# A change to a kernel

A Trainium2 kernel in raw Bass. Each change is traced through the code before it is run; then its result is given, and at the end why.

## The inputs

From the reference program:

~~~python
kernel_name = 'mk_lm_tower_d1_tok_ids768_r4_ab4a9c'
~~~

The reference program's inputs, by name, type and shape:

~~~text
x: int32 [128, 128]
L0_tok_W: float32 [192, 8000]
L0_attn_w_qkv: float32 [192, 576]
L0_attn_b_qkv: float32 [576]
L0_attn_w_out: float32 [192, 192]
L0_attn_b_out: float32 [192]
L0_ffn_ln1_g: float32 [192]
L0_ffn_ln1_b: float32 [192]
L0_ffn_in_w: float32 [576, 192]
L0_ffn_in_b: float32 [576]
L0_ffn_out_w: float32 [192, 192]
L0_ffn_out_b: float32 [192]
L0_ffn_mlp_w1: float32 [192, 768]
L0_ffn_mlp_b1: float32 [768]
L0_ffn_mlp_w2: float32 [768, 192]
L0_ffn_mlp_b2: float32 [192]
L0_ffn_ln2_g: float32 [192]
L0_ffn_ln2_b: float32 [192]
L0_ffn_gate_w: float32 [4, 192]
L0_ffn_gate_b: float32 [4]
L0_ffn_exp_w1: float32 [4, 192, 768]
L0_ffn_exp_b1: float32 [4, 768]
L0_ffn_exp_w2: float32 [4, 768, 192]
L0_ffn_exp_b2: float32 [4, 192]
~~~

## The kernel

This version passes the check below. Parts that the changes do not touch are left out, as marked.

~~~python
import concourse.bass as bass
from concourse import mybir
from contextlib import ExitStack
F32 = mybir.dt.float32
F32R = mybir.dt.float32r
I32 = mybir.dt.int32
ALU = mybir.AluOpType
ACT = mybir.ActivationFunctionType
AX = mybir.AxisListType
P = 128
E = 192
EB = E - P
EW = P + 2 * EB
H = 12
D = E // H
HID = 768
MH = HID // P
NEXP = 4
NB = 1 + NEXP
T = 4
N = T * P
QH = 4
UPL = T * H // QH
VW = D + 1
LAG = 3
EPS = 1e-5
SCALE = float(D) ** -0.5
UP = NB * MH
DN = NB * T
def merged_order():
    order = "FAFFAFFAFAFAFAFAFAFAAFAFAAFAFAFAFFFFFFFAFAFAFAFAFFAFFAFFAFAFAFAFFAFFAFFAFAFAFAFAFFFAFFFAFAAFAFAFAFAAAAAAAAAAAAA"
    n_a, n_f = order.count("A"), order.count("F")
    order += "A" * (ATT_STEPS - n_a) + "F" * (FFN_STEPS - n_f)
    assert order.count("A") == ATT_STEPS and order.count("F") == FFN_STEPS
    return order
ATT_STEPS = 2 * (5 + T + UPL + LAG + 3)
GATE_PARTS = 3
FFN_STEPS = 4 + GATE_PARTS + NB * (MH + T)
def tower(nc, x_ids, W, qkv_w, qkv_b, out_w, out_b, ln1_g, ln1_b, mlp_w1, mlp_b1, mlp_w2, mlp_b2,
# ... lines 40 to 43 left out
    with ctx:
        def sb(name, shape, dt=F32):
            return ctx.enter_context(nc.sbuf_tensor(name, shape, dt))
        per_group = {}
        names = {}
        def sem(name, count=0):
            s = ctx.enter_context(nc.semaphore(name))
            per_group[name] = count
            names[id(s)] = name
            return s
        names = {}
        def count(s, g, n):
            return g * per_group[names[id(s)]] + n
        def any_yet(s, g, n):
            return not isinstance(g, int) or count(s, g, n) > 0
        def apart(eng, g):
            if not isinstance(g, int):
                eng.sem_inc(unused, 1)
        bank = [ctx.enter_context(nc.psum_tensor(f"bank{i}", [P, 512], F32)) for i in range(8)]
        U, DB, A = bank[0:2], bank[2:4], bank[4:8]
        class Wide:
            def __init__(self, name, cols):
                self.cols = cols
                self.hi = sb(name + "_hi", [P, cols], F32R)
                self.lo = sb(name + "_lo", [P, cols], F32R)
                self.tail = sb(name + "_tail", [P, cols], F32R)
        wqkv = [Wide(f"wqkv{L}", 3 * E) for L in range(2)]
        wout = [Wide(f"wout{L}", E) for L in range(2)]
        w1 = [Wide(f"w1_{b}", HID) for b in range(NB)]
        wgate = Wide("wgate", NEXP)
        w2 = [sb(f"w2_{b}", [P, MH, E]) for b in range(NB)]
        qkb = [sb(f"qkb{L}", [P, 4]) for L in range(2)]
        b1 = sb("b1", [P, NB, MH])
        vb = [sb(f"vb{L}", [P, E]) for L in range(2)]
        ob = [sb(f"ob{L}", [P, E]) for L in range(2)]
        mb2 = sb("mb2", [P, E])
        gb = sb("gb", [P, NEXP])
        eb2 = sb("eb2", [64, NEXP, E], F32R)
        ones = sb("ones", [64, P], F32R)
        g1c = sb("g1c", [P, 2])
# ... lines 84 to 86 left out
        ident = sb("ident", [P, P])
        hmask = sb("hmask", [P, QH])
        before = sb("before", [P, NEXP, NEXP])
        mhalf = sb("mhalf", [P, T])
        idx = sb("idx", [P, T], I32)
        keep = sb("keep", [P, T])
        r0 = sb("r0", [P, T, EW])
        r1 = sb("r1", [P, T, E])
        nx = sb("nx", [P, T, EW])
        xa = [sb(f"xa{i}", [P, N], F32R) for i in range(4)]
        qk = sb("qk", [P, 4, N])
        km = sb("km", [P, 2, QH, P])
        km2 = sb("km2", [EB, QH, P])
        prob = sb("prob", [P, 2, QH, P])
        probt = sb("probt", [P, QH, P])
        val = sb("val", [P, T, H, VW])
        mx = sb("mx", [P, 2, QH])
        rinv = sb("rinv", [P, 2, QH])
        a_bn = sb("a_bn", [P, T, 6])
        a_mv = sb("a_mv", [P, T, 2])
        a_ve = sb("a_ve", [P, T])
        a_rs = sb("a_rs", [P, T])
        xf = sb("xf", [P, T, E])
        fa = [sb(f"fa{i}", [P, N], F32R) for i in range(4)]
        n3 = sb("n3", [P, T, EW])
        hid = sb("hid", [P, 2, MH, N])
        f_bn = sb("f_bn", [P, T, 6])
        f_mv = sb("f_mv", [P, T, 2])
        f_ve = sb("f_ve", [P, T])
        f_rs = sb("f_rs", [P, T])
        lg = sb("lg", [P, T, NEXP])
        gt = sb("gt", [P, T, NEXP, NEXP])
        eq = sb("eq", [P, T, NEXP, NEXP])
        sel = sb("sel", [P, T, NEXP])
        lmx = sb("lmx", [P, T])
        ldx = sb("ldx", [P, T, NEXP])
        lex = sb("lex", [P, T, NEXP])
        lsm = sb("lsm", [P, T])
        lri = sb("lri", [P, T])
        comb = sb("comb", [P, T, NEXP])
        unused = sem("unused")
        small_in = sem("small_in")
# ... lines 129 to 162 left out
        pt_done = sem("pt_done", 2 * UPL)
        pt_out = sem("pt_out", 2 * UPL)
        pv_done = sem("pv_done", 2 * UPL)
        rinv_ready = sem("rinv_ready", 2 * UPL)
        ctx_done = sem("ctx_done", 2 * UPL)
# ... lines 168 to 171 left out
        f_tr = sem("f_tr", 4)
        f_hi = sem("f_hi", 4)
        f_lo = sem("f_lo", 4)
        up_done = sem("up_done", UP)
        gelu_done = sem("gelu_done", UP)
        dn_done = sem("dn_done", DN)
        dn_out = sem("dn_out", DN)
# ... lines 179 to 185 left out
        gate_done = sem("gate_done", 1)
        lg_ready = sem("lg_ready", 1)
        GATE_STEPS = 10
# ... lines 189 to 195 left out
        def wide_pieces(w, src, gain=None, job=None):
            pieces.append(("head", w, src, gain, job))
            pieces.append(("tail", w, src, gain, job))
# ... lines 199 to 206 left out
        QK_COLS = [(0, P), (P, EB), (E, P), (E + P, EB)]
# ... lines 208 to 210 left out
        def _(sp):
            def small(dst, src):
                sp.dma_start(dst, src).then_inc(small_in, 16)
            sp.wait_ge(const_ready, 1)
            for L in range(2):
# ... lines 216 to 246 left out
            def load_idx(g):
                if any_yet(emb_in, g, 0):
                    sp.wait_ge(emb_in, count(emb_in, g, 0))
                if any_yet(keep_ready, g, 0):
                    sp.wait_ge(keep_ready, count(keep_ready, g, 0))
                sp.dma_start(idx[:, :], x_ids[:, bass.ds(g * T, T)]).then_inc(idx_in, 16)
            def store(g):
                for t in range(T):
                    sp.wait_ge(dn_out, count(dn_out, g, DN - T + t + 1))
                    sp.dma_start(out[bass.ds(g * T + t, 1), :, :].rearrange("s p n -> p (s n)"),
                                 xf[:, t, :]).then_inc(out_written, 16)
            load_idx(0)
            load_idx(1)
# ... lines 260 to 265 left out
        def count_in(i):
            return sum(32 if pieces[j][0] == "tail" else 16 for j in range(i % 2, i + 1, 2))
        def drive(eng, attention, feed_forward):
            order = merged_order()
            for _ in attention(0):
                pass
            def both(g_att, g_ffn):
                a, f = attention(g_att), feed_forward(g_ffn)
                for c in order:
                    next(a if c == "A" else f)
                for rest in (a, f):
                    assert next(rest, None) is None
            both(1, 0)
            with eng.Fori(2, groups) as g:
                both(g, g - 1)
            for _ in feed_forward(groups - 1):
                pass
        @block.gpsimd
        def _(pool):
            step = [0]
            def const(ins, wait_too=True):
                ins.then_inc(const_step, 1)
                step[0] += 1
                if wait_too:
                    pool.wait_ge(const_step, step[0])
# ... lines 291 to 310 left out
            def rstd(g, stats, mv, ve, ve_sem, rs, rs_sem, n, last_use, last_n):
                if any_yet(stats, g, n):
                    pool.wait_ge(stats, count(stats, g, n))
                apart(pool, g)
                pool.tensor_scalar(ve[:, :], mv[:, :, 1], EPS, None, ALU.add).then_inc(ve_sem, 1)
                if any_yet(ve_sem, g, n):
                    pool.wait_ge(ve_sem, count(ve_sem, g, n))
                if any_yet(last_use, g, last_n):
                    pool.wait_ge(last_use, count(last_use, g, last_n))
                pool.tensor_tensor(out=rs[:, :], in0=ve[:, :], in1=mhalf[:, :], op=ALU.pow).then_inc(rs_sem, 1)
            def key_mask(g, L, t, rest):
                rows = slice(0, EB if rest else P)
                pool.wait_ge(qk_out, count(qk_out, g, 4 * L + (4 if rest else 3)))
                if any_yet(s_done, g, UPL * L + (3 * t if rest else 3 * t - 4)):
                    pool.wait_ge(s_done, count(s_done, g, UPL * L + (3 * t if rest else 3 * t - 4)))
                pool.tensor_tensor(
                    out=km2[:, :, :] if rest else km[:, t % 2, :, :],
                    in0=qk[rows, 3 if rest else 2, t * P:(t + 1) * P].unsqueeze(1).to_broadcast([rows.stop, QH, P]),
                    in1=hmask[rows, :].unsqueeze(2).to_broadcast([rows.stop, QH, P]),
                    op=ALU.mult).then_inc(km_ready, 1)
            def attention(g):
                for L in range(2):
                    if L == 0:
# ... lines 334 to 336 left out
                        if any_yet(f_tr, g, -2):
                            pool.wait_ge(f_tr, count(f_tr, g, -2))
                        apart(pool, g)
                        for t in range(T):
# ... lines 341 to 363 left out
                    for s in range(UPL + LAG):
                        if s < UPL - 3 and s % 3 != 1:
                            key_mask(g, L, s // 3 + 1, s % 3 == 2)
                        yield
                    yield
                    yield
                    if L == 1:
                        pool.wait_ge(res_done, count(res_done, g, 8))
                        apart(pool, g)
                        pool.tensor_copy(r0[:, :, E:EW], r0[:, :, P:E]).then_inc(r0_dup, 1)
                    yield
            def feed_forward(g):
                pool.wait_ge(res_done, count(res_done, g, 8))
                if any_yet(out_written, g, 0):
                    pool.wait_ge(out_written, count(out_written, g, 0))
                pool.tensor_tensor(out=xf[:, :, :], in0=r0[:, :, 0:E],
                                   in1=mb2[:, :].unsqueeze(1).to_broadcast([P, T, E]), op=ALU.add).then_inc(handoff, 1)
                yield
                for b in range(NB):
                    for m in range(MH):
                        yield
                        if b == 1 and m < GATE_PARTS:
                            yield
                    for t in range(T):
                        yield
                    if b == 0:
                        rstd(g, f_stats_ready, f_mv, f_ve, f_ve_ready, f_rs, f_rstd_ready, 1, n3_ready, 0)
                        yield
                        pool.wait_ge(n3_ready, count(n3_ready, g, 1))
                        apart(pool, g)
                        pool.tensor_copy(n3[:, :, E:EW], n3[:, :, P:E]).then_inc(n3_dup, 1)
                        pool.tensor_tensor(out=xf[:, :, :], in0=xf[:, :, :], in1=r1[:, :, :],
                                           op=ALU.add).then_inc(acc_init, 1)
                        yield
                        yield
            drive(pool, attention, feed_forward)
        @block.scalar
        def _(act):
            def attention(g):
                for L in range(2):
                    for _ in range(3):
                        yield
                    for i in range(2):
                        act.wait_ge(att_tr, count(att_tr, g, 4 * L + i + 1))
                        if any_yet(op_done, g, 4 * L):
                            act.wait_ge(op_done, count(op_done, g, 4 * L))
                        act.activation(xa[2 * i][:, :], A[i][:, :], ACT.Copy).then_inc(att_hi, 1)
                    yield
                    if any_yet(s_done, g, UPL * L):
                        act.wait_ge(s_done, count(s_done, g, UPL * L))
                    if any_yet(km_ready, g, 2 * T * L):
                        act.wait_ge(km_ready, count(km_ready, g, 2 * T * L))
                    for c, bk in enumerate((2, 3, 0, 1)):
                        m = QK_COLS[c][1]
                        act.wait_ge(qk_done, count(qk_done, g, 4 * L + c + 1))
                        act.activation(qk[0:m, c, :], A[bk][0:m, :], ACT.Identity,
                                       bias=qkb[L][0:m, c:c + 1]).then_inc(qk_out, 1)
                    yield
                    for t in range(T):
                        yield
                    for s in range(UPL + LAG):
                        if 2 <= s < UPL + 2:
                            n = UPL * L + s - 2
                            act.wait_ge(pt_done, count(pt_done, g, n + 1))
                            if any_yet(pv_done, g, n):
                                act.wait_ge(pv_done, count(pv_done, g, n))
                            act.activation(probt[:, :, :].rearrange("p h q -> p (h q)"), A[2 + s % 2][:, :],
                                           ACT.Copy).then_inc(pt_out, 1)
                        if s < UPL:
                            act.wait_ge(less_max, count(less_max, g, UPL * L + s + 1))
                            act.activation(prob[:, s % 2, :, :], prob[:, s % 2, :, :], ACT.Exp,
                                           scale=SCALE).then_inc(exp_done, 1)
                        yield
                    for i in range(2):
                        act.wait_ge(att_tr, count(att_tr, g, 4 * L + i + 3))
                        act.wait_ge(v_done, count(v_done, g, 4 * L + 4))
                        act.activation(xa[2 * i][:, :], A[i][:, :], ACT.Copy).then_inc(att_hi, 1)
                    yield
                    yield
                    yield
            def feed_forward(g):
                def high(first):
                    for i in range(2):
                        act.wait_ge(f_tr, count(f_tr, g, first + i + 1))
                        if any_yet(up_done, g, MH if first else 0):
                            act.wait_ge(up_done, count(up_done, g, MH if first else 0))
                        if any_yet(gate_done, g, 0):
                            act.wait_ge(gate_done, count(gate_done, g, 0))
                        act.activation(fa[2 * i][:, :], DB[i][:, :], ACT.Copy).then_inc(f_hi, 1)
                high(0)
                yield
                for b in range(NB):
                    for m in range(MH):
                        u = MH * b + m
                        act.wait_ge(up_done, count(up_done, g, u + 1))
                        if any_yet(dn_done, g, T * max(b - 1, 0)):
                            act.wait_ge(dn_done, count(dn_done, g, T * max(b - 1, 0)))
                        act.activation(hid[:, b % 2, m, :], U[u % 2][:, :], ACT.Gelu,
                                       bias=b1[:, b, m:m + 1]).then_inc(gelu_done, 1)
                        yield
                        if b == 1 and m < GATE_PARTS:
                            if m == 1:
                                act.wait_ge(gate_step, count(gate_step, g, 7))
                                if any_yet(comb_ready, g, 0):
                                    act.wait_ge(comb_ready, count(comb_ready, g, 0))
                                act.activation(lex[:, :, :], ldx[:, :, :], ACT.Exp).then_inc(gate_exp, 1)
                            yield
                    for t in range(T):
                        yield
                    if b == 0:
                        yield
                        yield
                        high(2)
                        yield
            act.wait_ge(ready, 1)
            drive(act, attention, feed_forward)
        @block.vector
        def _(dve):
# ... lines 482 to 484 left out
            def link(ins):
                bstep[0] += 1
                ins.then_inc(bias_step, 1)
                dve.wait_ge(bias_step, bstep[0])
# ... lines 489 to 507 left out
            for half in range(2):
                src = U[half]
                ex = src[:, 0:NEXP * MH].rearrange("p (e m) -> p e m", e=NEXP)
                link(dve.tensor_tensor(out=b1[:, 1:NB, :], in0=ex, in1=b1[:, 1:NB, :], op=ALU.add))
                for c, (c0, m) in enumerate(QK_COLS):
                    link(dve.tensor_tensor(out=qkb[1][0:m, c:c + 1], in0=src[0:m, 24 + c:25 + c],
                                           in1=qkb[1][0:m, c:c + 1], op=ALU.add))
                link(dve.tensor_tensor(out=vb[1][:, :], in0=src[:, 64:64 + E], in1=vb[1][:, :], op=ALU.add))
                link(dve.tensor_tensor(out=gb[:, :], in0=src[:, 32:32 + NEXP], in1=gb[:, :], op=ALU.add))
            e2 = r1[:, :, :].rearrange("p t n -> p (t n)")
            eo = eb2[:, :, :].rearrange("p e n -> p (e n)")
# ... lines 519 to 522 left out
            def statistics(g, src, bn, bn_sem, mv, st_sem, n):
                for t in range(T):
                    ins = dve.bn_stats(out=bn[:, t, :], in_=src[:, t, 0:E])
                ins.then_inc(bn_sem, 1)
                if any_yet(bn_sem, g, n):
                    dve.wait_ge(bn_sem, count(bn_sem, g, n))
                apart(dve, g)
                for t in range(T):
                    ins = dve.bn_aggr(out=mv[:, t, :], in_=bn[:, t, :])
                ins.then_inc(st_sem, 1)
            def normalise(g, dst, src, mv, rs, rs_sem, n, done):
                if any_yet(rs_sem, g, n):
                    dve.wait_ge(rs_sem, count(rs_sem, g, n))
                for t in range(T):
                    ins = dve.tensor_scalar(dst[:, t, 0:E], src[:, t, 0:E], mv[:, t, 0:1], rs[:, t:t + 1],
                                            ALU.subtract, ALU.mult)
                ins.then_inc(done, 1)
            def attention(g):
                for L in range(2):
                    if L == 0:
# ... lines 543 to 547 left out
                        for t in range(T):
                            ins = dve.tensor_scalar(r0[:, t, 0:E], r0[:, t, 0:E], keep[:, t:t + 1], None, ALU.mult)
                        ins.then_inc(h0_ready, 1)
                        dve.wait_ge(h0_ready, count(h0_ready, g, 1))
                        statistics(g, r0, a_bn, bn_ready, a_mv, stats_ready, 1)
                    else:
                        dve.wait_ge(res_done, count(res_done, g, 4))
                        statistics(g, r1, a_bn, bn_ready, a_mv, stats_ready, 2)
                        yield
                        normalise(g, r0, r1, a_mv, a_rs, rstd_ready, 2, x1_ready)
                        dve.wait_ge(x1_ready, count(x1_ready, g, 1))
                        statistics(g, r0, a_bn, bn_ready, a_mv, stats_ready, 3)
                    yield
                    if any_yet(att_tr, g, 4 * L):
                        dve.wait_ge(att_tr, count(att_tr, g, 4 * L))
                    normalise(g, nx, r0, a_mv, a_rs, rstd_ready, 1 if L == 0 else 3, nx_ready)
                    yield
                    for i in range(2):
# ... lines 566 to 571 left out
                    yield
                    if any_yet(pv_done, g, UPL * L):
                        dve.wait_ge(pv_done, count(pv_done, g, UPL * L))
                    for t in range(T):
                        dve.wait_ge(v_done, count(v_done, g, 4 * L + t + 1))
# ... lines 577 to 580 left out
                    for s in range(UPL + LAG):
                        if s < UPL:
                            n = UPL * L + s
                            dve.wait_ge(s_done, count(s_done, g, n + 1))
                            scores = A[s % 2][:, :].rearrange("p (h k) -> p h k", h=QH)
                            dve.tensor_reduce(mx[:, s % 2, :], scores, AX.X, ALU.max).then_inc(max_done, 1)
                            dve.wait_ge(max_done, count(max_done, g, n + 1))
                            if any_yet(pt_done, g, n - 1):
                                dve.wait_ge(pt_done, count(pt_done, g, n - 1))
                            dve.tensor_tensor(out=prob[:, s % 2, :, :], in0=scores,
                                              in1=mx[:, s % 2, :].unsqueeze(2).to_broadcast([P, QH, P]),
                                              op=ALU.subtract).then_inc(less_max, 1)
                        if s >= 3:
                            u = s - 3
                            n = UPL * L + u
                            t, c = divmod(u, 3)
                            dve.wait_ge(pv_done, count(pv_done, g, n + 1))
                            o = A[2 + u % 2][:, 0:QH * VW].rearrange("p (h w) -> p h w", h=QH)
                            if any_yet(ctx_done, g, n - 1):
                                dve.wait_ge(ctx_done, count(ctx_done, g, n - 1))
                            dve.reciprocal(rinv[:, u % 2, :], o[:, :, D]).then_inc(rinv_ready, 1)
                            dve.wait_ge(rinv_ready, count(rinv_ready, g, n + 1))
                            dve.wait_ge(att_tr, count(att_tr, g, 4 * L + 2))
                            for c0 in [c * QH * D] + [E] * (c == 2):
                                ins = dve.tensor_tensor(
                                    out=nx[:, t, c0:c0 + QH * D].rearrange("p (h d) -> p h d", h=QH),
                                    in0=o[:, :, 0:D], in1=rinv[:, u % 2, :].unsqueeze(2).to_broadcast([P, QH, D]),
                                    op=ALU.mult)
                            ins.then_inc(ctx_done, 1)
                        yield
                    for i in range(2):
# ... lines 612 to 620 left out
                    for t in range(T):
                        dve.wait_ge(op_done, count(op_done, g, 4 * L + t + 1))
                        dst = r1 if L == 0 else r0
                        dve.tensor_tensor(out=dst[:, t, 0:E], in0=A[2 + t % 2][:, 0:E], in1=r0[:, t, 0:E],
                                          op=ALU.add).then_inc(res_done, 1)
                        if t % 2:
                            yield
            def feed_forward(g):
                def low(first):
                    for i in range(2):
                        dve.wait_ge(f_hi, count(f_hi, g, first + i + 1))
                        if any_yet(up_done, g, MH if first else 0):
                            dve.wait_ge(up_done, count(up_done, g, MH if first else 0))
                        if any_yet(gate_done, g, 0):
                            dve.wait_ge(gate_done, count(gate_done, g, 0))
                        dve.tensor_tensor(out=fa[2 * i + 1][:, :], in0=DB[i][:, :], in1=fa[2 * i][:, :].bitcast(F32),
                                          op=ALU.subtract).then_inc(f_lo, 1)
                low(0)
                yield
                for b in range(NB):
                    for m in range(MH):
                        yield
                        if b == 1 and m < GATE_PARTS:
                            if m == 1:
                                gate_order(g)
                            elif m == 2:
                                gate_weights(g)
                            yield
                    for t in range(T):
                        d = T * b + t
                        dve.wait_ge(dn_done, count(dn_done, g, d + 1))
                        if b == 0:
                            dve.wait_ge(handoff, count(handoff, g, 1))
                            dve.tensor_tensor(out=xf[:, t, :], in0=DB[t % 2][:, 0:E], in1=xf[:, t, :],
                                              op=ALU.add).then_inc(dn_out, 1)
                        else:
                            dve.wait_ge(acc_init, count(acc_init, g, 1))
                            dve.wait_ge(comb_ready, count(comb_ready, g, 1))
                            if any_yet(dn_out, g, d + 1 - T):
                                dve.wait_ge(dn_out, count(dn_out, g, d + 1 - T))
                            dve.scalar_tensor_tensor(out=xf[:, t, :], in0=DB[t % 2][:, 0:E],
                                                     scalar=comb[:, t, b - 1:b], in1=xf[:, t, :],
                                                     op0=ALU.mult, op1=ALU.add).then_inc(dn_out, 1)
                        yield
                    if b == 0:
                        dve.wait_ge(dn_out, count(dn_out, g, T))
                        statistics(g, xf, f_bn, f_bn_ready, f_mv, f_stats_ready, 1)
                        yield
                        if any_yet(f_tr, g, 0):
                            dve.wait_ge(f_tr, count(f_tr, g, 0))
                        normalise(g, n3, xf, f_mv, f_rs, f_rstd_ready, 1, n3_ready)
                        yield
                        low(2)
                        yield
            gate_steps = [0]
            def link_gate(g, ins):
                gate_steps[0] += 1
                ins.then_inc(gate_step, 1)
                dve.wait_ge(gate_step, count(gate_step, g, gate_steps[0]))
            def gate_order(g):
                gate_steps[0] = 0
                full = [P, T, NEXP, NEXP]
                dve.wait_ge(gate_done, count(gate_done, g, 1))
                dve.tensor_tensor(out=lg[:, :, :], in0=DB[0][:, 0:T * NEXP].rearrange("p (t e) -> p t e", t=T),
                                  in1=gb[:, :].unsqueeze(1).to_broadcast([P, T, NEXP]), op=ALU.add).then_inc(lg_ready, 1)
                dve.wait_ge(lg_ready, count(lg_ready, g, 1))
                mine = lg[:, :, :].unsqueeze(3).to_broadcast(full)
                other = lg[:, :, :].unsqueeze(2).to_broadcast(full)
                link_gate(g, dve.tensor_tensor(out=gt[:, :, :, :], in0=other, in1=mine, op=ALU.is_gt))
                link_gate(g, dve.tensor_tensor(out=eq[:, :, :, :], in0=other, in1=mine, op=ALU.is_equal))
                link_gate(g, dve.tensor_tensor(out=eq[:, :, :, :], in0=eq[:, :, :, :],
                                       in1=before[:, :, :].unsqueeze(1).to_broadcast(full), op=ALU.mult))
                link_gate(g, dve.tensor_tensor(out=gt[:, :, :, :], in0=gt[:, :, :, :], in1=eq[:, :, :, :], op=ALU.add))
                link_gate(g, dve.tensor_reduce(sel[:, :, :], gt[:, :, :, :], AX.X, ALU.add))
                link_gate(g, dve.tensor_reduce(lmx[:, :], lg[:, :, :], AX.X, ALU.max))
                link_gate(g, dve.tensor_tensor(out=ldx[:, :, :], in0=lg[:, :, :],
                                       in1=lmx[:, :].unsqueeze(2).to_broadcast([P, T, NEXP]), op=ALU.subtract))
            def gate_weights(g):
                dve.wait_ge(gate_exp, count(gate_exp, g, 1))
                link_gate(g, dve.scalar_tensor_tensor(out=sel[:, :, :], in0=sel[:, :, :], scalar=2.0, in1=lex[:, :, :],
                                              op0=ALU.is_lt, op1=ALU.mult))
                link_gate(g, dve.tensor_reduce(lsm[:, :], sel[:, :, :], AX.X, ALU.add))
                link_gate(g, dve.reciprocal(lri[:, :], lsm[:, :]))
                assert gate_steps[0] == GATE_STEPS
                if any_yet(dn_out, g, 0):
                    dve.wait_ge(dn_out, count(dn_out, g, 0))
                dve.tensor_tensor(out=comb[:, :, :], in0=sel[:, :, :],
                                  in1=lri[:, :].unsqueeze(2).to_broadcast([P, T, NEXP]),
                                  op=ALU.mult).then_inc(comb_ready, 1)
            drive(dve, attention, feed_forward)
        @block.tensor
        def _(pe):
            pe.wait_ge(const_ready, 1)
            pe.wait_ge(small_in, 16 * n_small)
            for i in folds:
# ... lines 716 to 719 left out
                K = P if half == 0 else EB
                bias = (b1c if gain is g1c else b2c)[0:K, half:half + 1]
                if job == "qkv":
                    for c, (c0, m) in enumerate(QK_COLS):
                        pe.matmul(U[half][0:m, 24 + c:25 + c], s[0:K, c0:c0 + m], bias, start=True, stop=True)
                    mm = pe.matmul(U[half][:, 64:64 + E], bias.to_broadcast([K, P]), s[0:K, 2 * E:3 * E],
                                   start=True, stop=True)
                elif job == "gate":
                    mm = pe.matmul(U[half][:, 32:32 + NEXP], bias.to_broadcast([K, P]), s[0:K, 0:NEXP],
                                   start=True, stop=True)
                else:
                    for m in range(MH):
                        mm = pe.matmul(U[half][:, job * MH + m:job * MH + m + 1], s[0:K, m * P:(m + 1) * P], bias,
                                       start=True, stop=True)
                mm.then_inc(folded, 1)
            pe.wait_ge(ready, 1)
            pe.wait_ge(w2_in, 16 * NB)
            def weights_first(dst, w, c0, m, x):
                cols = slice(c0, c0 + m)
                pe.matmul(dst, w.hi[:, cols], x[0][:, :], start=True, stop=False)
                pe.matmul(dst, w.hi[:, cols], x[1][:, :], start=False, stop=False)
                pe.matmul(dst, w.lo[:, cols], x[0][:, :], start=False, stop=False)
                pe.matmul(dst, w.tail[:, cols], x[2][:, :], start=False, stop=False)
                return pe.matmul(dst, w.tail[:, cols], x[3][:, :], start=False, stop=True)
            def tokens_first(dst, x, t, w, c0, m):
                cols, tok = slice(c0, c0 + m), slice(t * P, (t + 1) * P)
                pe.matmul(dst, x[0][:, tok], w.hi[:, cols], start=True, stop=False)
                pe.matmul(dst, x[0][:, tok], w.lo[:, cols], start=False, stop=False)
                pe.matmul(dst, x[1][:, tok], w.hi[:, cols], start=False, stop=False)
                pe.matmul(dst, x[2][:, tok], w.tail[:, cols], start=False, stop=False)
                return pe.matmul(dst, x[3][:, tok], w.tail[:, cols], start=False, stop=True)
            def to_columns(dst, src, c0):
                for t in range(T):
                    mm = pe.transpose(dst[:, t * P:(t + 1) * P], src[:, t, c0:c0 + P], ident[:, :])
                return mm
            def attention(g):
                for L in range(2):
# ... lines 757 to 759 left out
                    if any_yet(att_lo, g, 4 * L - 1):
                        pe.wait_ge(att_lo, count(att_lo, g, 4 * L - 1))
                    to_columns(A[0], nx, 0).then_inc(att_tr, 1)
                    pe.wait_ge(nx_dup, count(nx_dup, g, L + 1))
                    if any_yet(att_lo, g, 4 * L):
                        pe.wait_ge(att_lo, count(att_lo, g, 4 * L))
                    to_columns(A[1], nx, P).then_inc(att_tr, 1)
                    yield
                    pe.wait_ge(att_lo, count(att_lo, g, 4 * L + 2))
# ... lines 769 to 774 left out
                    for t in range(T):
                        if t < 2:
                            pe.wait_ge(qk_out, count(qk_out, g, 4 * L + t + 1))
                        else:
                            pe.wait_ge(v_out, count(v_out, g, 4 * L + t - 1))
                        tokens_first(A[2 + t % 2][:, 0:E], xa, t, wqkv[L], 2 * E, E).then_inc(v_done, 1)
                        yield
                    for s in range(UPL + LAG):
                        if 2 <= s < UPL + 2:
                            u = s - 2
                            n = UPL * L + u
                            pe.wait_ge(exp_done, count(exp_done, g, n + 1))
                            if u < 2:
                                pe.wait_ge(v_out, count(v_out, g, 4 * L + u + 3))
                            else:
                                pe.wait_ge(ctx_done, count(ctx_done, g, n - 1))
                            for j in range(QH):
                                mm = pe.transpose(A[2 + u % 2][:, j * P:(j + 1) * P], prob[:, u % 2, j, :], ident[:, :])
                            mm.then_inc(pt_done, 1)
                        if s < UPL:
                            n = UPL * L + s
                            t, c = divmod(s, 3)
                            rows = slice(EB * (c % 2), EB * (c % 2) + EB)
                            pe.wait_ge(qk_out, count(qk_out, g, 4 * L + 4))
                            pe.wait_ge(km_ready, count(km_ready, g, 2 * T * L + 2 * t + (2 if c == 2 else 1)))
                            if s >= 2:
                                pe.wait_ge(less_max, count(less_max, g, n - 1))
                            pe.matmul(A[s % 2][:, :], qk[rows, c // 2, t * P:(t + 1) * P],
                                      km2[:, :, :] if c == 2 else km[rows, t % 2, :, :], start=True, stop=True).then_inc(s_done, 1)
                        if s >= 3:
                            u = s - 3
                            n = UPL * L + u
                            t, c = divmod(u, 3)
                            pe.wait_ge(pt_out, count(pt_out, g, n + 1))
                            pe.wait_ge(v_out, count(v_out, g, 4 * L + t + 1))
                            for j in range(QH):
                                mm = pe.matmul(A[2 + u % 2][:, VW * j:VW * (j + 1)], probt[:, j, :],
                                               val[:, t, QH * c + j, :], start=True, stop=True)
                            mm.then_inc(pv_done, 1)
                        yield
                    pe.wait_ge(ctx_done, count(ctx_done, g, UPL * (L + 1)))
                    pe.wait_ge(less_max, count(less_max, g, UPL * (L + 1)))
                    to_columns(A[0], nx, 0).then_inc(att_tr, 1)
                    to_columns(A[1], nx, P).then_inc(att_tr, 1)
                    yield
                    pe.wait_ge(att_lo, count(att_lo, g, 4 * L + 4))
                    for t in range(T):
                        if t >= 2:
                            pe.wait_ge(res_done, count(res_done, g, 4 * L + t - 1))
                        tokens_first(A[2 + t % 2][:, 0:E], xa, t, wout[L], 0, E).then_inc(op_done, 1)
                        if t % 2:
                            yield
            def feed_forward(g):
                pe.wait_ge(res_done, count(res_done, g, 8))
                if any_yet(dn_out, g, 0):
                    pe.wait_ge(dn_out, count(dn_out, g, 0))
                to_columns(DB[0], r0, 0).then_inc(f_tr, 1)
                pe.wait_ge(r0_dup, count(r0_dup, g, 1))
                to_columns(DB[1], r0, P).then_inc(f_tr, 1)
                yield
                for b in range(NB):
                    for m in range(MH):
                        u = MH * b + m
                        pe.wait_ge(f_lo, count(f_lo, g, 2 if b == 0 else 4))
                        if any_yet(gelu_done, g, u - 1):
                            pe.wait_ge(gelu_done, count(gelu_done, g, u - 1))
                        weights_first(U[u % 2][:, :], w1[b], m * P, P, fa).then_inc(up_done, 1)
                        yield
                        if b == 1 and m < GATE_PARTS:
                            if m == 0:
                                pe.wait_ge(f_lo, count(f_lo, g, 4))
                                for t in range(T):
                                    mm = tokens_first(DB[0][:, t * NEXP:(t + 1) * NEXP], fa, t, wgate, 0, NEXP)
                                mm.then_inc(gate_done, 1)
                            yield
                    for t in range(T):
                        d = T * b + t
                        if b == 1 and t == 0:
                            pe.wait_ge(lg_ready, count(lg_ready, g, 1))
                        elif t >= 2 or b >= 2:
                            if any_yet(dn_out, g, d - 1):
                                pe.wait_ge(dn_out, count(dn_out, g, d - 1))
                        dst, tok = DB[t % 2][:, 0:E], slice(t * P, (t + 1) * P)
                        if b > 0:
                            pe.matmul(dst, ones[:, :], eb2[:, b - 1, :], start=True, stop=False)
                        for m in range(MH):
                            if t == 0:
                                pe.wait_ge(gelu_done, count(gelu_done, g, MH * b + m + 1))
                            mm = pe.matmul(dst, hid[:, b % 2, m, tok], w2[b][:, m, :], start=(b == 0 and m == 0),
                                           stop=(m == MH - 1))
                        mm.then_inc(dn_done, 1)
                        yield
                    if b == 0:
                        yield
                        yield
                        pe.wait_ge(n3_ready, count(n3_ready, g, 1))
                        pe.wait_ge(dn_out, count(dn_out, g, T))
                        to_columns(DB[0], n3, 0).then_inc(f_tr, 1)
                        pe.wait_ge(n3_dup, count(n3_dup, g, 1))
                        to_columns(DB[1], n3, P).then_inc(f_tr, 1)
                        yield
            drive(pe, attention, feed_forward)
def kernel(**inputs):
    import numpy as np
    import concourse.bacc as bacc
    from concourse.bass_utils import run_bass_kernel_spmd as run
    nc = bacc.Bacc("TRN2", target_bir_lowering=False, num_devices=1)
    arrays = {}
    def dram(name, a):
        a = np.ascontiguousarray(a)
        arrays[f"in_{name}"] = a
        return nc.dram_tensor(f"in_{name}", a.shape, mybir.dt.from_np(a.dtype), kind="ExternalInput").ap()
    i = {k: np.asarray(v) for k, v in inputs.items()}
    seqs, toks = i["x"].shape
    args = [
        dram("ids", i["x"].T), dram("table", i["L0_tok_W"].T),
        [dram("qkv_w0", i["L0_attn_w_qkv"]), dram("qkv_w1", i["L0_ffn_in_w"].T)],
        [dram("qkv_b0", i["L0_attn_b_qkv"]), dram("qkv_b1", i["L0_ffn_in_b"])],
        [dram("out_w0", i["L0_attn_w_out"]), dram("out_w1", i["L0_ffn_out_w"].T)],
        [dram("out_b0", i["L0_attn_b_out"]), dram("out_b1", i["L0_ffn_out_b"])],
        dram("ln1_g", i["L0_ffn_ln1_g"]), dram("ln1_b", i["L0_ffn_ln1_b"]),
        dram("mlp_w1", i["L0_ffn_mlp_w1"]), dram("mlp_b1", i["L0_ffn_mlp_b1"].reshape(MH, P).T),
        dram("mlp_w2", i["L0_ffn_mlp_w2"]), dram("mlp_b2", i["L0_ffn_mlp_b2"]),
        dram("ln2_g", i["L0_ffn_ln2_g"]), dram("ln2_b", i["L0_ffn_ln2_b"]),
        dram("gate_w", i["L0_ffn_gate_w"].T), dram("gate_b", i["L0_ffn_gate_b"]),
        dram("exp_w1", i["L0_ffn_exp_w1"]),
        dram("exp_b1", i["L0_ffn_exp_b1"].reshape(NEXP * MH, P).T),
        dram("exp_w2", i["L0_ffn_exp_w2"]), dram("exp_b2", i["L0_ffn_exp_b2"]),
    ]
    out = nc.dram_tensor("out", (seqs, toks, E), F32, kind="ExternalOutput").ap()
    tower(nc, *args, out)
    r = run(nc, [arrays], core_ids=[0])
    return r.results[0]["out"]
~~~

## The check

Each version is built for the chip and then run in the instruction-level simulator with its race detector on. The run must end, and the outputs must be finite and agree with the reference within bounds. A version can fail by a data race, a semaphore race, a deadlock, NaN or inf, wrong values, a read of memory that it has not written, or a refusal by the build. The simulator fills memory that was never written with NaN and refuses most reads of bytes that still belong to an earlier tile. The race detector takes semaphore waits and drains, with what follows from them, as order. Queue order serves between TensorE's matmuls and transposes, except in the row-tile case below; on another engine it does not order a compute instruction's write after an earlier compute instruction's read, whatever the distance. It also counts as data races, when nothing orders them, two engines on one PSUM bank and 32-partition quadrant, reads included; two matmuls from different row tiles of one tiling mode into one bank and quadrant; and two Pool instructions in which different Q7 cores both read or both write the same 16 partitions, the cores being counted from each operand's start partition. A wait on an engine's compute instruction covers its earlier compute instructions. Most reads of SBUF or PSUM bytes last written under another tensor's name are refused, padding included.

## Change 1, to the kernel above

~~~diff
--- before.py
+++ after.py
@@ -25,6 +25,8 @@
 LAG = 3
 EPS = 1e-5
 SCALE = float(D) ** -0.5
+G0 = E
+O0 = G0 + 64
 UP = NB * MH
 DN = NB * T
 def merged_order():
@@ -98,7 +100,7 @@
         km = sb("km", [P, 2, QH, P])
         km2 = sb("km2", [EB, QH, P])
         prob = sb("prob", [P, 2, QH, P])
-        probt = sb("probt", [P, QH, P])
+        probt = sb("probt", [P, 2, QH, P])
         val = sb("val", [P, T, H, VW])
         mx = sb("mx", [P, 2, QH])
         rinv = sb("rinv", [P, 2, QH])
@@ -425,9 +427,9 @@
                         if 2 <= s < UPL + 2:
                             n = UPL * L + s - 2
                             act.wait_ge(pt_done, count(pt_done, g, n + 1))
-                            if any_yet(pv_done, g, n):
-                                act.wait_ge(pv_done, count(pv_done, g, n))
-                            act.activation(probt[:, :, :].rearrange("p h q -> p (h q)"), A[2 + s % 2][:, :],
+                            if any_yet(pv_done, g, n - 1):
+                                act.wait_ge(pv_done, count(pv_done, g, n - 1))
+                            act.activation(probt[:, s % 2, :, :].rearrange("p h q -> p (h q)"), A[2 + s % 2][:, :],
                                            ACT.Copy).then_inc(pt_out, 1)
                         if s < UPL:
                             act.wait_ge(less_max, count(less_max, g, UPL * L + s + 1))
@@ -449,7 +451,7 @@
                             act.wait_ge(up_done, count(up_done, g, MH if first else 0))
                         if any_yet(gate_done, g, 0):
                             act.wait_ge(gate_done, count(gate_done, g, 0))
-                        act.activation(fa[2 * i][:, :], DB[i][:, :], ACT.Copy).then_inc(f_hi, 1)
+                        act.activation(fa[2 * i][:, :], U[i][:, :], ACT.Copy).then_inc(f_hi, 1)
                 high(0)
                 yield
                 for b in range(NB):
@@ -595,7 +597,7 @@
                             n = UPL * L + u
                             t, c = divmod(u, 3)
                             dve.wait_ge(pv_done, count(pv_done, g, n + 1))
-                            o = A[2 + u % 2][:, 0:QH * VW].rearrange("p (h w) -> p h w", h=QH)
+                            o = DB[u % 2][:, O0:O0 + QH * VW].rearrange("p (h w) -> p h w", h=QH)
                             if any_yet(ctx_done, g, n - 1):
                                 dve.wait_ge(ctx_done, count(ctx_done, g, n - 1))
                             dve.reciprocal(rinv[:, u % 2, :], o[:, :, D]).then_inc(rinv_ready, 1)
@@ -633,7 +635,7 @@
                             dve.wait_ge(up_done, count(up_done, g, MH if first else 0))
                         if any_yet(gate_done, g, 0):
                             dve.wait_ge(gate_done, count(gate_done, g, 0))
-                        dve.tensor_tensor(out=fa[2 * i + 1][:, :], in0=DB[i][:, :], in1=fa[2 * i][:, :].bitcast(F32),
+                        dve.tensor_tensor(out=fa[2 * i + 1][:, :], in0=U[i][:, :], in1=fa[2 * i][:, :].bitcast(F32),
                                           op=ALU.subtract).then_inc(f_lo, 1)
                 low(0)
                 yield
@@ -681,7 +683,7 @@
                 gate_steps[0] = 0
                 full = [P, T, NEXP, NEXP]
                 dve.wait_ge(gate_done, count(gate_done, g, 1))
-                dve.tensor_tensor(out=lg[:, :, :], in0=DB[0][:, 0:T * NEXP].rearrange("p (t e) -> p t e", t=T),
+                dve.tensor_tensor(out=lg[:, :, :], in0=DB[0][:, G0:G0 + T * NEXP].rearrange("p (t e) -> p t e", t=T),
                                   in1=gb[:, :].unsqueeze(1).to_broadcast([P, T, NEXP]), op=ALU.add).then_inc(lg_ready, 1)
                 dve.wait_ge(lg_ready, count(lg_ready, g, 1))
                 mine = lg[:, :, :].unsqueeze(3).to_broadcast(full)
@@ -787,7 +789,7 @@
                             if u < 2:
                                 pe.wait_ge(v_out, count(v_out, g, 4 * L + u + 3))
                             else:
-                                pe.wait_ge(ctx_done, count(ctx_done, g, n - 1))
+                                pe.wait_ge(pt_out, count(pt_out, g, n - 1))
                             for j in range(QH):
                                 mm = pe.transpose(A[2 + u % 2][:, j * P:(j + 1) * P], prob[:, u % 2, j, :], ident[:, :])
                             mm.then_inc(pt_done, 1)
@@ -807,8 +809,10 @@
                             t, c = divmod(u, 3)
                             pe.wait_ge(pt_out, count(pt_out, g, n + 1))
                             pe.wait_ge(v_out, count(v_out, g, 4 * L + t + 1))
+                            if any_yet(ctx_done, g, n - 1):
+                                pe.wait_ge(ctx_done, count(ctx_done, g, n - 1))
                             for j in range(QH):
-                                mm = pe.matmul(A[2 + u % 2][:, VW * j:VW * (j + 1)], probt[:, j, :],
+                                mm = pe.matmul(DB[u % 2][:, O0 + VW * j:O0 + VW * (j + 1)], probt[:, u % 2, j, :],
                                                val[:, t, QH * c + j, :], start=True, stop=True)
                             mm.then_inc(pv_done, 1)
                         yield
@@ -826,11 +830,11 @@
                             yield
             def feed_forward(g):
                 pe.wait_ge(res_done, count(res_done, g, 8))
-                if any_yet(dn_out, g, 0):
-                    pe.wait_ge(dn_out, count(dn_out, g, 0))
-                to_columns(DB[0], r0, 0).then_inc(f_tr, 1)
+                if any_yet(gelu_done, g, 0):
+                    pe.wait_ge(gelu_done, count(gelu_done, g, 0))
+                to_columns(U[0], r0, 0).then_inc(f_tr, 1)
                 pe.wait_ge(r0_dup, count(r0_dup, g, 1))
-                to_columns(DB[1], r0, P).then_inc(f_tr, 1)
+                to_columns(U[1], r0, P).then_inc(f_tr, 1)
                 yield
                 for b in range(NB):
                     for m in range(MH):
@@ -843,17 +847,16 @@
                         if b == 1 and m < GATE_PARTS:
                             if m == 0:
                                 pe.wait_ge(f_lo, count(f_lo, g, 4))
+                                if any_yet(lg_ready, g, 0):
+                                    pe.wait_ge(lg_ready, count(lg_ready, g, 0))
                                 for t in range(T):
-                                    mm = tokens_first(DB[0][:, t * NEXP:(t + 1) * NEXP], fa, t, wgate, 0, NEXP)
+                                    mm = tokens_first(DB[0][:, G0 + t * NEXP:G0 + (t + 1) * NEXP], fa, t, wgate, 0, NEXP)
                                 mm.then_inc(gate_done, 1)
                             yield
                     for t in range(T):
                         d = T * b + t
-                        if b == 1 and t == 0:
-                            pe.wait_ge(lg_ready, count(lg_ready, g, 1))
-                        elif t >= 2 or b >= 2:
-                            if any_yet(dn_out, g, d - 1):
-                                pe.wait_ge(dn_out, count(dn_out, g, d - 1))
+                        if any_yet(dn_out, g, d - 1):
+                            pe.wait_ge(dn_out, count(dn_out, g, d - 1))
                         dst, tok = DB[t % 2][:, 0:E], slice(t * P, (t + 1) * P)
                         if b > 0:
                             pe.matmul(dst, ones[:, :], eb2[:, b - 1, :], start=True, stop=False)
@@ -868,10 +871,10 @@
                         yield
                         yield
                         pe.wait_ge(n3_ready, count(n3_ready, g, 1))
-                        pe.wait_ge(dn_out, count(dn_out, g, T))
-                        to_columns(DB[0], n3, 0).then_inc(f_tr, 1)
+                        pe.wait_ge(gelu_done, count(gelu_done, g, MH))
+                        to_columns(U[0], n3, 0).then_inc(f_tr, 1)
                         pe.wait_ge(n3_dup, count(n3_dup, g, 1))
-                        to_columns(DB[1], n3, P).then_inc(f_tr, 1)
+                        to_columns(U[1], n3, P).then_inc(f_tr, 1)
                         yield
             drive(pe, attention, feed_forward)
 def kernel(**inputs):
~~~

### Trace

1. The diff, hunk by hunk.
- Constants `G0` = 192 and `O0` = 256.
- `probt` gains a slot axis, [P, 2, QH, P].
- ScalarE copy into `probt[:, s % 2]`; its `pv_done` wait drops from n to n − 1.
- ScalarE `high` reads `U[i]` in place of `DB[i]`.
- VectorE reads the PV result `o` from `DB[u % 2]`, columns 256..323.
- VectorE `low` reads `U[i]`.
- `gate_order` reads `DB[0]` columns 192..207.
- TensorE transposes of `prob` wait on `pt_out` n − 1 in place of `ctx_done` n − 1.
- PV matmuls write `DB[u % 2]` from column 256, read `probt[:, u % 2]`, and wait on `ctx_done` n − 1.
- First `to_columns` of `feed_forward` goes to `U`; the `dn_out` wait becomes `gelu_done` 0.
- Gate matmuls write `DB[0]` from column 192 after `lg_ready` 0.
- Down projection: the `lg_ready` 1 wait is removed and `dn_out` d − 1 is waited on always.
- Second `to_columns` goes to `U` after `gelu_done` MH in place of `dn_out` T.

2. Shapes and legality. D = 16, VW = 17, QH·VW = 68, so `o` spans columns 256..323 of a 512-column bank. The gate spans 192..207 and the down projection 0..191, so the three ranges are disjoint in bytes. `probt` grows by 4·128·4 = 2048 bytes per partition; the total cannot be formed, since some allocations are left out. TensorE writes PSUM, and ScalarE and VectorE read it with one PSUM input each, which is legal.

3. The `probt` slots. ScalarE at step s writes slot s % 2 for unit u = s − 2, which equals u % 2, the slot TensorE reads. The slot's previous reader is the PV of unit n − 2, which raises `pv_done` to n − 1. For n = 2 the wait is 1, the PV of unit 0; for n = 23 it is 22, unit 21. The write-after-read is ordered by `act.wait_ge(pv_done, count(pv_done, g, n - 1))`. The first read follows `pt_out` n + 1.

4. Banks `A[2]`, `A[3]`. These now hold only transposed probabilities during the s loop. The transposes of unit u ≥ 2 overwrite what ScalarE copied for unit n − 2, and that copy raises `pt_out` to n − 1, exactly the new wait. The output projection later writes the same banks after `ctx_done` UPL·(L+1), which follows `pv_done` and `pt_out` of the last unit. No gap here.

5. Banks `U` as transpose targets. `to_columns(U[0], r0, 0)` waits on `gelu_done` count(g, 0), all 30 Gelu reads of the previous group. ScalarE reads `U[i]` after `f_tr`, and VectorE after `f_hi` first + i + 1, so the two readers take turns per bank. The up matmul u = 0 waits on `f_lo` 2, and u = 6 waits on `f_lo` 4. The second pair of transposes waits on `gelu_done` 6, the reads of u = 0..5. Each overwrite has its wait.

6. Gate in `DB[0]`. The gate matmuls (b = 1, m = 0) write `DB[0]`, last read in this stream by VectorE at d = 2. `pe.wait_ge(n3_ready, count(n3_ready, g, 1))` precedes them on TensorE, and `n3_ready` comes from a VectorE instruction after `dn_out` 4, so that read is covered.

7. The removed `lg_ready` 1 wait. Is the down matmul d = 4 (b = 1, t = 0) into `DB[0]` still ordered after the VectorE read of the gate logits in that bank? Its own wait is `dn_out` 3, earlier than `gate_order`. But TensorE at u = 9 waits on `gelu_done` 8 (u = 7), and at u = 10 on `gelu_done` 9 (u = 8, m = 2). ScalarE issues that Gelu after `act.wait_ge(gate_step, count(gate_step, g, 7))`, which follows the `lg` read on VectorE. The chain survives the removal.

8. Sharing of `DB` between the two streams. Is a PV write into a `DB` bank ordered against VectorE's reads of the down projection in the same bank, and the reverse? The Trainium skill, PSUM — Partial Sum Buffer, states that two engines on one bank and quadrant collide even at disjoint columns, and that guards must go by bank. All accesses here span 128 partitions. `attention(0)` runs alone, where `ctx_done` n − 1 covers the read of unit n − 2 in the same bank. The mixing starts in `both(1, 0)`.

9. Step numbering. ATT_STEPS = 2·(5 + 4 + 12 + 3 + 3) = 54, yet ScalarE yields 3 + 1 + 1 + 4 + 15 + 3 = 27 per layer, which is 54 in all and agrees. Step s of layer 0 is attention step 10 + s, so the PV of unit u is step 13 + u. In `feed_forward`: F1 transposes, F2–7 up b = 0, F8–11 down d = 0..3, F12–14 norm, F15–23 up b = 1 with gate, F24–27 down d = 4..7.

10. Walking the order string. "FAFFAFFAF" gives F6, A3. Five "AF" pairs give F11, A8. "AAF" gives A10, F12; "AF" A11, F13; "AAF" A13, F14; "AF" A14, F15; "AF" A15, F16. Then A16 is followed by seven F, F17–F23. Then come A17, F24, A18, F25, A19, F26, A20, F27.

11. Trip A17, F24. A17 is s = 7, u = 4, bank `DB[0]`. TensorE writes the PV of unit 4 and raises `pv_done`, then at F24 starts d = 4 into `DB[0][:, 0:E]`. Its waits are `dn_out` 3 and `gelu_done` 7..12. VectorE at A17 waits on `pv_done` 5 and reads `DB[0]` columns 256..323 in `reciprocal` and `tensor_tensor`. The first matmul of d = 4 (`ones`, `eb2`) precedes even the `gelu_done` waits. The latest VectorE event known to TensorE is `less_max` 6 or `ctx_done` 3 in A17, both before this read. Nothing orders these two accesses.

12. Trip F25, A19, for the reverse direction. F25 writes d = 5 into `DB[1]`, right after A18 wrote unit 5 into `DB[1]`, the same pattern as step 11. A19 writes unit 6 into `DB[0]` after `ctx_done` 5, the unit-4 read at VectorE's A17, and `less_max` 8, from VectorE's A18 (s = 8), which is issued after VectorE's F24 read of d = 4. That direction is covered here; the step-11 direction is not.

13. An earlier meeting? A15 (u = 2, `DB[0]`) is followed by the gate matmuls at F16 into `DB[0]`. They wait on `f_lo` 4 (VectorE F14) and `lg_ready` 0. TensorE's A15 waited on `less_max` 4 from VectorE's A14 and `ctx_done` 1. VectorE's A15 read of unit 2 in `DB[0]` comes after both, so the gate write is unordered against it. This is the first collision in program order.

14. Accumulation groups. Each group lies within one step on TensorE, and matmuls complete in program order, so no `start=True` falls inside another open group. Values would survive.

15. Deadlock. Every new wait refers to an increment from an earlier step of the shared order, or earlier in the same step's chain, so no cycle forms. Partly left out: attention; nothing above rests on those lines.

16. Weighing. Slots, `A` banks and `U` banks close. The `DB` banks carry TensorE writes (gate at F16, down projection at F24 onward) with no order against VectorE's reads of the PV result in the same bank and quadrants. The missing order is structural, so it holds on every schedule, from group 1 on. The forecast is a data race reported as a PSUM bank conflict on `DB[0]`.

Verdict before the run: it fails with a data race (chance of passing: 3 in 100).

### Result

The version failed with a data race.

~~~text
PsumBankConflict: PSUM bank conflict (core 0): DVE READ(bank2) and the earlier PE WRITE(bank2) both use PSUM bank 2, partitions 0-31, and nothing orders them: the earlier instruction is PE instruction #605 and engine DVE is only synchronized with PE instructions through #585.
Prior Instruction I-4422 :  PE Matmult out=[dt.float32@bank2_set+204:[[512, 128], [1, 4]]] in=[dt.float32r@wgate_tail_set:[[4, 128], [1, 4]], dt.float32r@fa3_set+384:[[512, 128], [1, 128]]] start_tensor_calc=False stop_tensor_calc=True tile_size=(128, 128) tile_position=(0, 0)  update:S[gate_done]++1
Current Instruction I-2235 : DVE Reciprocal wait:S[ctx_done]>=25 out=[dt.float32@rinv_set:[[8, 128], [1, 4]]] in=[dt.float32@bank2_set+272:[[512, 128], [17, 4]]]  update:S[rinv_ready]++1
~~~

## Trying a fix

Step 13 named this pair: `bank2_set+204` is gate column 192 + 12 on PE, `+272` is unit 2's denominator 256 + 16, and `ctx_done>=25` is 24 + 1 in group 1. Step 11's down-projection writes need the same guard, and PV writes the reverse one.

~~~diff
--- before.py
+++ after.py
@@ -751,4 +751,9 @@
                 pe.matmul(dst, x[2][:, tok], w.tail[:, cols], start=False, stop=False)
                 return pe.matmul(dst, x[3][:, tok], w.tail[:, cols], start=False, stop=True)
+            pv_reads, ffn_reads = {}, {}
+            def reads_done(reads, k):
+                if k in reads:
+                    s, gs, n = reads.pop(k)
+                    pe.wait_ge(s, count(s, gs, n))
             def to_columns(dst, src, c0):
                 for t in range(T):
@@ -812,10 +817,13 @@
                             if any_yet(ctx_done, g, n - 1):
                                 pe.wait_ge(ctx_done, count(ctx_done, g, n - 1))
+                            reads_done(ffn_reads, u % 2)
                             for j in range(QH):
                                 mm = pe.matmul(DB[u % 2][:, O0 + VW * j:O0 + VW * (j + 1)], probt[:, u % 2, j, :],
                                                val[:, t, QH * c + j, :], start=True, stop=True)
                             mm.then_inc(pv_done, 1)
+                            pv_reads[u % 2] = (ctx_done, g, n + 1)
                         yield
                     pe.wait_ge(ctx_done, count(ctx_done, g, UPL * (L + 1)))
+                    pv_reads.clear()
                     pe.wait_ge(less_max, count(less_max, g, UPL * (L + 1)))
                     to_columns(A[0], nx, 0).then_inc(att_tr, 1)
@@ -850,7 +858,9 @@
                                 if any_yet(lg_ready, g, 0):
                                     pe.wait_ge(lg_ready, count(lg_ready, g, 0))
+                                reads_done(pv_reads, 0)
                                 for t in range(T):
                                     mm = tokens_first(DB[0][:, G0 + t * NEXP:G0 + (t + 1) * NEXP], fa, t, wgate, 0, NEXP)
                                 mm.then_inc(gate_done, 1)
+                                ffn_reads[0] = (lg_ready, g, 1)
                             yield
                     for t in range(T):
@@ -858,4 +868,5 @@
                         if any_yet(dn_out, g, d - 1):
                             pe.wait_ge(dn_out, count(dn_out, g, d - 1))
+                        reads_done(pv_reads, t % 2)
                         dst, tok = DB[t % 2][:, 0:E], slice(t * P, (t + 1) * P)
                         if b > 0:
@@ -867,4 +878,5 @@
                                            stop=(m == MH - 1))
                         mm.then_inc(dn_done, 1)
+                        ffn_reads[t % 2] = (dn_out, g, d + 1)
                         yield
                     if b == 0:
~~~

Each PE stream now waits for the other stream's last VectorE read of the same `DB` bank. Those reads stand earlier in the merged order, so no cycle should form. `pv_reads` is empty at trip boundaries, and F8 and F9 renew `ffn_reads` before A13, so no stale group index is used. The remaining risks are additional register-held wait values on TensorE and a fault in another bank that the first one hid. Chance of passing: 85 in 100.

The patched version passed the check.

The run confirms that the patched version passes with the gate, down-projection and PV guards together; it was not run on a chip. The patch cures the fault and keeps both `DB` banks shared. TensorE now waits for VectorE's reads of the other stream. No run tested a guard alone, and the one through `lg_ready` repeats order that `gate_step` 7 already gives before A17. The printed code shows no other place to mend.

## Why change 1 failed

The rule is in the message and in the Trainium skill, PSUM — Partial Sum Buffer: two engines on one bank and quadrant collide even at disjoint columns. A chip would be harmed too (not run): an overlap raises an error and readers mostly get wrong data. Before the change, PV results lived in `A[2 + u % 2]`, and `feed_forward` used no `A` bank.

The trace in hindsight. Step 13 decided it. Two of its details are false. `less_max` 4 is raised at s = 3 (A13), not at A14, and the `lg_ready` 0 wait is skipped in `feed_forward(0)`. Its conclusion stands.

Step 12 is false in "`less_max` 8, from VectorE's A18 (s = 8)" and "That direction is covered here". At s = 9 TensorE waits on `less_max` 8, raised at s = 7 (A17), before VectorE's F24 read of d = 4. In the failing version the unit-6 write is unordered against that read as well (not run alone).

Step 11 is false in naming `less_max` 6 or `ctx_done` 3 as the latest VectorE event known to TensorE: by the chain of step 7, the `gelu_done` waits carry `gate_step` 7 from F18. That event also precedes the unit-4 read, so the conclusion stands. Its collision, d = 4 against unit 4, was not run alone. The patched version orders both directions, through `pv_reads` and `ffn_reads`.

Step 9 counted the attention steps on ScalarE and carried the numbering over to TensorE and VectorE, whose `attention` code is partly left out, so step 15's "nothing above rests on those lines" says too much. The statement in the try that F8 and F9 come before A13 rests on this numbering too. The message agrees with the numbering: 605 − 585 = 20, the 4·5 gate matmuls.

To carry over. When a change packs results of two interleaved streams into disjoint columns of one PSUM bank, check that any two accesses by different engines to the same bank and 32-partition quadrant, reads included, are ordered by semaphore waits, drains or what follows from them, across the streams and in both directions. Disjoint columns give no protection within a bank and quadrant.
